# A change to a kernel

A Trainium2 kernel in raw Bass for eight cores. Each change is traced through the code before it is run; then its result is given, and at the end why.

## The inputs

From the reference program:

~~~python
kernel_name = 'mk_recurrent_d2_jaxref_r8_a1a90c'
~~~

The reference program's inputs, by name, type and shape, before any split over the cores:

~~~text
L0_attn_x: float32 [4, 1024, 128]
L0_attn_g1: float32 [128]
L0_attn_b1: float32 [128]
L0_attn_Wqkv_a: float32 [128, 384]
L0_attn_bqkv_a: float32 [384]
L0_attn_Wp_a: float32 [128, 128]
L0_attn_bp_a: float32 [128]
L0_attn_Wqkv_s: float32 [128, 384]
L0_attn_bqkv_s: float32 [384]
L0_attn_Wo_s: float32 [128, 128]
L0_attn_bo_s: float32 [128]
L0_attn_Wo: float32 [128, 128]
L0_attn_bo: float32 [128]
L0_attn_gm: float32 [128]
L0_attn_bm: float32 [128]
L0_attn_W1: float32 [128, 512]
L0_attn_b1m: float32 [512]
L0_attn_W2: float32 [512, 128]
L0_attn_b2m: float32 [128]
L0_ffn_W_fc: float32 [512, 128]
L0_ffn_ln_w: float32 [512]
L0_ffn_ln_b: float32 [512]
L0_ffn_W_proj: float32 [128, 512]
L1_attn_wq: float32 [1024, 128]
L1_attn_wk: float32 [1024, 128]
L1_attn_wv: float32 [1024, 128]
L1_attn_wo: float32 [128, 1024]
L1_ffn_w_gate: float32 [352, 128]
L1_ffn_w_up: float32 [352, 128]
L1_ffn_w_down: float32 [128, 352]
~~~

## The kernel

This version passes the check below. Parts that the changes do not touch are left out, as marked.

~~~python
from contextlib import ExitStack
import numpy as np
import concourse.bass as bass
from concourse import mybir
F32 = mybir.dt.float32
F32R = mybir.dt.float32r
BF16 = mybir.dt.bfloat16
I32 = mybir.dt.int32
ALU = mybir.AluOpType
ACT = mybir.ActivationFunctionType
X = mybir.AxisListType.X
NB, L, C = 1, 1024, 128
NCORES, NSEQ = 8, 4
P = 128
T = L // P
H0, E0 = 16, 8
# ... lines 17 to 19 left out
FF, FB = 512, 4
FI = 352
QB = 16
WIN_SCALE = float(np.float32(1) / np.sqrt(np.float32(E0)))
L1_SCALE = float(E1) ** -0.5
NEG = -1e30
LN_EPS = 1e-5
# ... lines 27 to 29 left out
W_QKVA, W_QKVS, W_PA, W_OS, W_O, W_1, W_2, W_FC, W_PROJ = 0, 384, 768, 896, 1024, 1152, 1664, 2176, 2688
W_N = 3200
V_G1, V_B1, V_BQA, V_BKA, V_BQS, V_BKS, V_BPA, V_BOS, V_GM, V_BM, V_B1M, V_LNW, V_LNB = (
    0, 1, 2, 3, 4, 5, 6, 7, 8, 9, 10, 14, 18)
V_N = 22
R_BV, R_BO, R_B2 = 0, 256, 384
R_N = 512
JOBS = (
    [("xaT", "a", 0), ("ka", "v", 1), ("qa", "v", 2), ("ks", "a", 3)]
    + [(f"KT{t}", "av"[t % 2], t) for t in range(4)]
# ... lines 40 to 55 stand in the diff
    def __call__(self, b, count):
        return self.sem, b * self.per_seq + (self.before + count)
TQ = T // 2
# ... lines 59 to 64 left out
NPAIR = H1 // 2
# ... lines 66 to 93 left out
VPAD = 24 + 32 * H0
RING = ring_order()
RING_AT = {use: at for at, use in enumerate(RING)}
RING_BANKS = (4, 5, 7)
T_ORDER = ((0, 1, 2, 4, 3), (1, 2, 0, 4, 3))
# ... lines 99 to 104 stand in the diff
            return ctx.enter_context(nc.sbuf_tensor(name, shape, dt))
        def sem(name):
            return ctx.enter_context(nc.semaphore(name))
        def sig(name, per_seq, before=0):
            return Signal(sem(name), per_seq, before)
        cst = sb("cst", [P, C_N])
        vec = sb("vec", [P, V_N])
        row = sb("row", [P, R_N])
        ident = cst[:, C_ID:C_ID + P]
# ... lines 114 to 118 left out
        sel = [cst[:, C_SELA:C_SELA + P], cst[:, C_SELB:C_SELB + P]]
        neg = sb("neg", [P, P])
        mhalf = sb("mhalf", [P, T])
# ... lines 122 to 125 left out
        bsum = sb("bsum", [P, 1])
# ... lines 127 to 130 left out
        xs = sb("xs", [P, T, C])
        xn = sb("xn", [P, T, C])
        xa = sb("xa", [P, T, C])
        tmp = sb("tmp", [P, T, C])
        st = sb("st", [P, 8, T])
        hst = sb("hst", [P, 5, T])
        xnT = sb("xnT", [P, L])
        xaT = sb("xaT", [P, L])
        wdT = xaT[:, TQ * P:TQ * P + 3 * P].rearrange("p (k n) -> p k n", k=3)
        sumT = sb("sumT", [P, L])
        x1 = sb("x1", [P, T, C])
        s0 = sb("s0", [P, T, C])
        gate = sb("gate", [P, T, C])
        xc = sumT[:, :].rearrange("p (t c) -> p t c", t=T)
# ... lines 145 to 174 left out
        with ExitStack() as layer0:
# ... lines 176 to 190 left out
            rdenT, qf, kf, z0, z1, z2, z3, zfree, ktok_, state_ = (work[:, k * L:(k + 1) * L] for k in range(10))
            ktok, state = (w.rearrange("p (t c) -> p t c", t=T) for w in (ktok_, state_))
            val = sb0("val", [P, T, 2 * C])
            winT = sb0("winT", [P, L])
            linT = sb0("linT", [P, L])
# ... lines 196 to 198 left out
            lin_rd = z3[:, :].rearrange("p (t h e) -> p t h e", t=T, e=E0)
            own_p = own_p + [linT[:, 0:GH * P].rearrange("p (j r) -> p j r", j=GH)]
        if True:
# ... lines 202 to 206 left out
            wqkT = sb1("wqkT", [P, 2, NPAIR, P])
# ... lines 208 to 220 left out
        oT = [hw_flat[:, k * 512:(k + 1) * 512] for k in range(2)] \
            + [w.rearrange("p t c -> p (t c)") for w in (xs[:, 0:TQ, :], xs[:, TQ:T, :])]
        rdT, xqT = (hw_flat[:, k * 512:(k + 1) * 512] for k in range(2, 4))
        xnq = xa[:, TQ:T, :]
        xdq = xa[:, 0:TQ, :]
        x1q = s0[:, 0:TQ, :]
        pair = [ctx.enter_context(nc.psum_tensor(f"pair{i}", [P, 2, 512], F32)) for i in range(4)]
        def flat(k):
# ... lines 229 to 240 stand in the diff
        row_in = sem("row_in")
        wts_in = sem("wts_in")
# ... lines 243 to 249 left out
        pool_const = sem("pool_const")
        filled = sig("filled", len(JOBS))
# ... lines 252 to 260 stand in the diff
        den_in = sig("denominator_products", 1)
        state_step = sig("state_step", T - 1)
# ... lines 263 to 273 left out
        kv_out = sig("kv_products", 2)
# ... lines 275 to 294 left out
        den_rec = sig("denominators_inverted", 1)
        den_wide = sig("denominators_spread", 1)
        rdl_full = sig("lin_rden_transposed", 2)
        rdl_out = sig("lin_rdenT_ready", 2)
# ... lines 299 to 306 stand in the diff
        g_full = sem("g_filled")
        g_ready = sem("g_ready")
# ... lines 309 to 335 left out
        fp4_abs = sem("fp4_abs_sign")
# ... lines 337 to 344 left out
        def drained(eng, b, name):
            k = JOB[name]
            eng.wait_ge(*(by_v if JOBS[k][1] == "v" else by_a)(b, drained_count(k)))
# ... lines 348 to 385 left out
        def _(sp):
            sp.dma_start(xs[:, :, :], x.rearrange("(t p) c -> p t c", p=P)).then_inc(x_in.sem, 16)
            sp.dma_start(wts[:, W_PA:W_N], wtab[:, W_PA:W_N]).then_inc(wts_in, 16)
# ... lines 389 to 394 left out
            drained(sp, 0, "QT3")
            sp.dma_start(hw[:, :, :, :], head_w).then_inc(hw_in, 16)
            sp.wait_ge(xb_ready.sem, 1)
            drained(sp, 0, "xnT")
# ... lines 399 to 401 left out
            sp.dma_start(xn[:, 6:8, :].rearrange("p t c -> p (t c)"), w_down[:, 0:2 * P]).then_inc(wstage_in, 16)
# ... lines 403 to 407 left out
        def _(pool):
            pool.memset(mhalf[:, :], -0.5).then_inc(pool_const, 1)
# ... lines 410 to 414 left out
            pool.wait_ge(pool_const, 5)
# ... lines 416 to 421 stand in the diff
            pool.tensor_scalar(wq, wq, WIN_SCALE, 0.0, ALU.mult, ALU.add).then_inc(wq_scaled, 1)
            rstd(0, 1, st[:, 5, :], st[:, 4, :])
            pool.wait_ge(set_v, 8)
            for k, w in enumerate((W_FC, W_PROJ)):
                m = wts[:, w:w + FF]
                above, below = ((linT, sumT)[k][:, n * FF:(n + 1) * FF] for n in range(2))
# ... lines 428 to 431 left out
            for b in range(NB):
                pool.wait_ge(row_in, 16)
                drained(pool, b, "xaT")
                pool.tensor_tensor(xa[:, :, :], xn[:, :, :], row[:, R_BO:R_BO + C].unsqueeze(1)
                                   .broadcast_to([P, T, C]), ALU.add).then_inc(xb_ready.sem, 1)
# ... lines 437 to 444 left out
                def pad_values(n):
                    if n == 0:
                        drained(pool, b, "v1")
# ... lines 448 to 454 left out
                def win_mask(u):
# ... lines 456 to 459 left out
                        pool.wait_ge(*win_pv(b, (u - 6) // 4 + 1))
# ... lines 461 to 470 stand in the diff
                def lin_values(n):
                    if n < 5:
                        pool.wait_ge(*win_pv(b, T - 1 if n < 2 else T))
                    else:
                        pool.wait_ge(*lin_pv(b, n - 4))
                    pool.tensor_copy(pad_heads(lin_pad[n % 5]), val[:, n, C:2 * C].rearrange("p (h e) -> p h e", e=E0))\
                        .then_inc(lin_padded.sem, 1)
                def lin_mask(n):
                    pool.wait_ge(*lin_raw(b, n + 1))
                    to = am[(4 * n + 3) % 8]
# ... lines 481 to 511 stand in the diff
                    fown[0] += 1
                    ins.then_inc(f_own, 1)
                    pool.wait_ge(f_own, fown[0])
                def own_blocks(dst, src):
                    flink(pool.tensor_scalar(tmp[:, 0:TQ, :], src[:, 0::2, :], pick[0], None, ALU.mult))
                    flink(pool.tensor_scalar(tmp[:, TQ:T, :], src[:, 1::2, :], pick[1], None, ALU.mult))
# ... lines 518 to 520 left out
                def fp4_step(part, n):
# ... lines 522 to 524 left out
                    b3 = lambda ap: ap.rearrange("p (n q) -> p n q", q=QB)
                    scale = lambda k: qsc[:, k, part * nb:part * nb + size // QB].unsqueeze(2)\
                        .broadcast_to([P, size // QB, QB])
                    if n == 0:
                        pool.wait_ge(fp4_abs, 2 * (part + 1))
# ... lines 530 to 535 left out
                    elif n < FP4_STEPS - 1:
# ... lines 537 to 543 left out
                        elif op == "step":
                            flink(pool.tensor_tensor(fy_, fy_, fz1[:, 0:size], ALU.add))
                        else:
                            flink(pool.tensor_scalar((fz0 if n == 3 else fz1)[:, 0:size], fa_, op, None, ALU.is_gt))
                    else:
                        dst = wdq if part == 0 else (
# ... lines 550 to 560 stand in the diff
                own_blocks(x1q, x1).then_inc(x1q_ready, 1)
# ... lines 562 to 565 left out
        def _(act):
            act.dma_start(vec[:, :], vtab).then_inc(vec_in, 16)
            act.dma_start(cst[:, :], ctab).then_inc(cst_in, 16)
            act.dma_start(wts[:, 0:W_PA], wtab[:, 0:W_PA]).then_inc(qkv_in, 16)
# ... lines 570 to 572 left out
            for dst, src, n in ((ident_b, C_ID, P), (causal_b, C_CAUS, 2 * P)):
                act.activation(dst[:, :], cst[:, src:src + n], ACT.Copy).then_inc(set_a, 1)
# ... lines 575 to 577 left out
            for k, reps_of in enumerate(((0, 1), (2, 3), (0, 2), (1, 3))):
                to = pick_rep[:, k, :, :].rearrange("p t (g r e) -> p t g r e", r=4, e=E0)
                for rep in reps_of:
                    act.activation(to[:, :, :, rep, :], id4, ACT.Copy).then_inc(reps, 1)
            for k, w in enumerate((W_FC, W_PROJ)):
                act.activation(gate[:, 4 * k:4 * k + 4, :].rearrange("p t c -> p (t c)"), wts[:, w:w + FF], ACT.Abs,
                               accum_out=rsum[:, k:k + 1]).then_inc(abs_sums, 1)
            act.wait_ge(set_v, 5)
            for b in range(NB):
                def full(name):
                    act.wait_ge(*filled(b, JOB[name] + 1))
                full("xaT")
                act.activation(xaT[:, :], jflat("xaT"), ACT.Identity, bias=vec[:, V_B1:V_B1 + 1],
                               scale=vec[:, V_G1:V_G1 + 1]).then_inc(by_a.sem, 1)
                def features(job, neg_part, pos_part, bias, minus_bias, scale):
# ... lines 593 to 595 left out
                    act.activation(pos_part[:, :], jflat(job), ACT.Relu, bias=bias, scale=scale).then_inc(by_a.sem, 1)
# ... lines 597 to 617 left out
                def win_exps(u):
# ... lines 619 to 622 left out
                    for j in range(GH):
                        h = GH * (u % 4) + j
                        ins = act.activation(pr[u % 3][:, j, :], S[:, j, P:2 * P], ACT.Exp,
                                             bias=nmx[:, u % 4, j:j + 1], accum_out=den[:, u // 4 % 2, h:h + 1])
                    ins.then_inc(win_exp.sem, 1)
                def win_rdenT(n):
# ... lines 629 to 631 left out
                    act.activation(rdT_w[:, :], bank(6)[:, 0:P], ACT.Copy).then_inc(win_rdT.sem, 1)
# ... lines 633 to 653 left out
                def lin_copy(n):
# ... lines 655 to 657 left out
                    elif n == 0:
# ... lines 659 to 704 stand in the diff
                    act.wait_ge(k_full, k_count(i, a))
                    act.activation(kT_hi[i % 2][:, a * 512:(a + 1) * 512], ring_bank("k", i, a), ACT.Copy)\
                       .then_inc(k_hi, 1)
                def q_hi_part(i):
                    act.wait_ge(q_full, i + 1)
                    act.activation(qT_hi[i % 2][:, :], ring_bank("q", i), ACT.Copy, scale=L1_SCALE).then_inc(q_hi, 1)
                def exp(i, n, h):
                    j = SLOTS[n]
                    act.wait_ge(s_max, (i * TQ + n) * 2 + h + 1)
                    act.activation(pb[2 * (i % 2) + h][:, P_AT[j]:P_AT[j] + WIDTH[j]], scores_of(j, h), ACT.Exp,
                                   bias=nm1[:, i % 2, h, j:j + 1], accum_out=dn1[:, i % 2, h, j:j + 1]).then_inc(s_exp, 1)
                def pt_part(p, g):
# ... lines 717 to 720 left out
                    act.activation(pt[n % NPT][0], ring_bank("t", p, g, 0), ACT.Copy).then_inc(t_a, 1)
# ... lines 722 to 725 left out
                def rdenT_part(p):
# ... lines 727 to 729 left out
                    act.activation(rdT, ring_bank("rd", p), ACT.Copy).then_inc(rT_ready, 1)
                def fp4_parts(part):
                    act.wait_ge(fp4_done, part)
                    if part == 1:
                        src, size = xnq.rearrange("p t n -> p (t n)"), TQ * C
                        act.wait_ge(xnq_ready, 1)
                    else:
                        src, size = hh[:, (part - 2) * 2:(part - 1) * 2, :].rearrange("p t n -> p (t n)"), HALF
                        act.wait_ge(x_by_v, 2 * (part - 1))
                    act.activation(fa[:, 0:size], src, ACT.Abs).then_inc(fp4_abs, 1)
# ... lines 740 to 814 left out
        def _(dve):
            own = [0]
            def bc(ap, n):
                return ap.unsqueeze(2).broadcast_to([P, ap.shape[1], n])
# ... lines 819 to 837 left out
            def center(link, b, k, src):
                for step in range(5):
                    center_step(link, src, step)
                dve.wait_ge(*rstd_out(b, k + 1))
# ... lines 842 to 880 left out
            for b in range(NB):
                own[0] = 0
                def link(ins):
                    own[0] += 1
                    ins.then_inc(v_own, 1)
                    dve.wait_ge(v_own, setup_steps + own[0])
                def full(name):
                    dve.wait_ge(*filled(b, JOB[name] + 1))
# ... lines 889 to 907 left out
                dve.tensor_copy(xnT[:, :], jflat("xnT")).then_inc(by_v.sem, 1)
# ... lines 909 to 947 left out
                for n in range(T + 1):
# ... lines 949 to 960 left out
                    if n == 6:
                        dve.wait_ge(*den_full(b, 1))
                        dve.tensor_scalar(z1[:, 0:P], bank(6)[:, 0:P], 1e-6, None, ALU.add).then_inc(den_out.sem, 1)
# ... lines 964 to 972 left out
                    if n == 6:
                        dve.wait_ge(*den_out(b, 1))
                        dve.reciprocal(z1[:, P:2 * P], z1[:, 0:P]).then_inc(den_rec.sem, 1)
# ... lines 976 to 983 left out
                def lin_norm(n):
# ... lines 985 to 988 left out
                    dve.tensor_tensor(linT[:, at], bank(6 + n % 2)[:, 0:P], rdenT[:, at], ALU.mult).then_inc(lin_out.sem, 1)
                for n in range(T + 1):
# ... lines 991 to 994 left out
                        lin_norm(n - 1)
# ... lines 996 to 1031 stand in the diff
                    dve.tensor_tensor(kT_lo[i % 2][:, at], ring_bank("k", i, a), kT_hi[i % 2][:, at], ALU.subtract)\
                       .then_inc(k_lo, 1)
# ... lines 1034 to 1037 left out
                def row_max(i, n, h):
                    j = SLOTS[n]
                    dve.wait_ge(s_full, (i * TQ + n) * 2 + h + 1)
                    dve.tensor_reduce(nm1[:, i % 2, h, j:j + 1], scores_of(j, h), X, ALU.max, negate=True).then_inc(s_max, 1)
                def row_rden(p):
# ... lines 1043 to 1046 left out
                    dve.tensor_copy(rd_wide, rd1[:, :, :].rearrange("p h j -> p j h").unsqueeze(3)
                                    .broadcast_to([P, TQ, 2, E1])).then_inc(r_ready, 1)
# ... lines 1049 to 1054 left out
                def out_part(p):
# ... lines 1056 to 1059 left out
                    dve.tensor_tensor(oT[p % 4], bank(6), rdT, ALU.mult).then_inc(o_ready, 1)
# ... lines 1061 to 1132 left out
                last = ring_bank("out", 1).rearrange("p (t c) -> p t c", t=TQ)
                link(dve.tensor_tensor(tmp[:, 0:TQ, :], last, gate[:, 0:TQ, :], ALU.mult))
                dve.tensor_tensor(xdq, tmp[:, 0:TQ, :], resid, ALU.add).then_inc(ready, 1)
        @block.tensor
        def _(pe):
            def mm(o, lhsT, rhs, start=True, stop=True, **kw):
                return pe.matmul(o, lhsT, rhs, start=start, stop=stop, **kw)
            pe.wait_ge(cst_in, 16)
            pe.wait_ge(pool_const, 5)
            pe.wait_ge(abs_sums, 2)
# ... lines 1143 to 1150 stand in the diff
                def transpose_tiles(name, src):
                    begin(name)
                    for t in range(T):
                        ins = pe.transpose(jtiles(name)[:, t, :], src[:, t, :], ident)
                    end(ins)
                def wide(name, lhsT, rhs):
                    begin(name)
                    for a in range(2):
                        ins = mm(jflat(name)[:, a * 512:(a + 1) * 512], lhsT, rhs[:, a * 512:(a + 1) * 512])
                    end(ins)
                pe.wait_ge(*xn_ready(b, 2))
                transpose_tiles("xaT", xa)
                drained(pe, b, "xaT")
# ... lines 1164 to 1177 left out
                drained(pe, b, "ka")
# ... lines 1179 to 1181 left out
                drained(pe, b, "qa")
                for t in range(4):
                    replicate(f"QT{t}", t, 0, qa_hi, qa_lo)
                transpose_tiles("xnT", xn)
# ... lines 1186 to 1299 left out
                def lin_values(n):
                    o = bank(6 + n % 2)
                    if n == 0:
                        pe.wait_ge(*rdl_out(b, 2))
                    elif n == 1:
# ... lines 1305 to 1313 stand in the diff
                    pe.wait_ge(*lin_own(b, n + 1))
                    for j in range(GH):
                        for g in range(4):
                            ins = mm(o[32 * g:32 * g + 32, 0:P], pad_window(lin_pad[n % 5], GH * g + j),
                                     am[(4 * n + g) % 8][:, j, :], start=(n == 0 and j == 0), stop=(j == GH - 1),
                                     skip_group_check=True)
                    ins.then_inc(lin_pv.sem, 1)
                def hidden(t):
                    if t >= 2:
                        pe.wait_ge(*fc_gelu(b, t - 1))
                    elif t == 0:
# ... lines 1325 to 1330 stand in the diff
                    for t in range(2 * n, min(2 * n + 2, T)):
# ... lines 1332 to 1391 stand in the diff
                    return ring_bank(*use)
                def proj_k(i, a):
                    mm(take("k", i, a), wqkT[:, 1, i, :], xnT[:, a * 512:(a + 1) * 512]).then_inc(k_full, 1)
                def proj_q(i):
                    mm(take("q", i), wqkT[:, 0, i, :], xqT).then_inc(q_full, 1)
                def scores(i, *slots):
# ... lines 1398 to 1470 left out
                def ffn(name):
# ... lines 1472 to 1490 left out
                    elif name[0] in "gu":
# ... lines 1492 to 1494 left out
                        ins = mm(o[:, 0:FI], xaT[:, t * P:(t + 1) * P], wgT[:, "gu".index(name[0]), :])
                    else:
                        k = int(name[3])
                        n = min(P, FI - k * P)
                        pe.wait_ge(fp4_done, 4)
# ... lines 1500 to 1512 stand in the diff
                for i in range(NPAIR + 2):
# ... lines 1514 to 1590 left out
        tri, full = (f > p) * np.float32(NEG), np.full((P, P), np.float32(NEG))
# ... lines 1592 to 1612 left out
~~~

## The check

Each version is built for the chip and then run in the instruction-level simulator with its race detector on. The run must end, and the outputs must be finite and agree with the reference within bounds. A version can fail by a data race, a semaphore race, a deadlock, NaN or inf, wrong values, a read of memory that it has not written, or a refusal by the build. The simulator fills memory that was never written with NaN and refuses most reads of bytes that still belong to an earlier tile. The race detector takes semaphore waits and drains, with what follows from them, as order. Queue order serves between TensorE's matmuls and transposes, except in the row-tile case below; on another engine it does not order a compute instruction's write after an earlier compute instruction's read, whatever the distance. It also counts as data races, when nothing orders them, two engines on one PSUM bank and 32-partition quadrant, reads included; two matmuls from different row tiles of one tiling mode into one bank and quadrant; and two Pool instructions in which different Q7 cores both read or both write the same 16 partitions, the cores being counted from each operand's start partition. A wait on an engine's compute instruction covers its earlier compute instructions. Most reads of SBUF or PSUM bytes last written under another tensor's name are refused, padding included.

## Change 1, to the kernel above

~~~diff
--- before.py
+++ after.py
@@ -40,16 +40,23 @@
     + [("qs", "a", 0)]
     + [(f"QT{t}", "av"[t % 2], (t + 1) % 4) for t in range(4)]
     + [("xnT", "v", 1), ("v0", "v", 3), ("v1", "v", 2),
-     ("sumT", "a", 0), ("fT_0", "a", 1), ("mixed", "v", 2), ("fT_1", "a", 3), ("fT_2", "a", 0), ("fT_3", "a", 1),
-     ("ffn", "a", 3), ("hT", "a", 2)]
-    + [(f"w1_{f}", "a", (0, 1, 3, 2)[f]) for f in range(FB)] + [("mlp", "v", 0)]
-    + [("x1T", "v", 2)]
+     ("sumT0", "a", "b4"), ("mixed0", "v", "b0"), ("sumT1", "a", "b5")]
+    + [("fT_00", "a", "b1"), ("fT_10", "a", "b2"), ("mixed1", "v", "b3"), ("fT_20", "a", "b6"), ("fT_30", "a", "b7")]
+    + [(f"fT_{f}1", "a", ("b1", "b2", "b6", "b7")[f]) for f in range(FB)]
+    + [("ffn0", "a", "b4"), ("ffn1", "a", "b5"), ("hT0", "a", "b0"), ("hT1", "a", "b3")]
+    + [(f"w1_{f}0", "a", ("b1", "b2", "b6", "b7")[f]) for f in range(FB)]
+    + [(f"w1_{f}1", "a", ("b4", "b5", "b1", "b2")[f]) for f in range(FB)]
+    + [("mlp0", "v", "b0"), ("mlp1", "v", "b3"), ("x1T0", "a", "b0"), ("x1T1", "a", "b3")]
 )
 JOB = {name: k for k, (name, _, _) in enumerate(JOBS)}
 def drained_count(k):
     return sum(1 for _, e, _ in JOBS[:k + 1] if e == JOBS[k][1])
-def before_on_pair(k):
-    return max((i for i in range(k) if JOBS[i][2] == JOBS[k][2]), default=None)
+def banks_of(k):
+    where = JOBS[k][2]
+    return (int(where[1]),) if isinstance(where, str) else (2 * where, 2 * where + 1)
+def before_on_banks(k):
+    last = {max((i for i in range(k) if n in banks_of(i)), default=None) for n in banks_of(k)}
+    return sorted(last - {None})
 class Signal:
     def __init__(self, sem, per_seq, before=0):
         self.sem, self.per_seq, self.before = sem, per_seq, before
@@ -99,6 +106,7 @@
 HALF = TQ // 2 * FI
 WN = 2 * 3 * P + FI
 FP4_STEPS = 18
+FP4_BEFORE = 7
 def program(nc, x, head_w, wv_t, wo_t, wtab, vtab, rtab, ctab, w_gate, w_up, w_down, out):
     with ExitStack() as ctx:
         def sb(name, shape, dt=F32):
@@ -229,12 +237,13 @@
             return pair[k][:, :, :].rearrange("p a n -> p (a n)")
         def tiles(k):
             return flat(k).rearrange("p (t n) -> p t n", n=P)
-        def jflat(name):
-            return flat(JOBS[JOB[name]][2])
-        def jtiles(name):
-            return tiles(JOBS[JOB[name]][2])
         def bank(n):
             return pair[n // 2][:, n % 2, :]
+        def jflat(name):
+            where = JOBS[JOB[name]][2]
+            return bank(int(where[1])) if isinstance(where, str) else flat(where)
+        def jtiles(name):
+            return jflat(name).rearrange("p (t n) -> p t n", n=P)
         vec_in = sem("vec_in")
         cst_in = sem("cst_in")
         qkv_in = sem("qkv_in")
@@ -252,9 +261,11 @@
         by_v = sig("drained_by_vector", sum(e == "v" for _, e, _ in JOBS))
         by_a = sig("drained_by_scalar", sum(e == "a" for _, e, _ in JOBS))
         v_own = sem("v_own")
-        stat_in = sig("stat_in", 5)
-        rstd_out = sig("rstd_out", 5)
-        xn_ready = sig("xn_ready", 5)
+        stat_in = sig("stat_in", 7)
+        rstd_out = sig("rstd_out", 7)
+        xn_ready = sig("xn_ready", 6)
+        ln_mean = sig("ln_mean", 4)
+        ln_sq = sig("ln_squares", 4)
         feat_neg = sig("feat_neg", 2)
         feat_exp = sig("feat_exp", 2)
         feat = sig("features", 2)
@@ -299,8 +310,9 @@
         lin_out = sig("lin_out", T)
         fc_full = sig("fc_filled", T)
         fc_gelu = sig("fc_gelu", T)
-        hid_mean = sig("hid_mean", 1)
+        hid_mean = sig("hid_mean", 4)
         hid_sq = sig("hid_squares", 1)
+        hid_shift = sig("hid_shift", 1)
         hid_norm = sig("hid_norm", T)
         xq_full = sem("xq_filled")
         xq_ready = sem("xq_ready")
@@ -416,6 +428,10 @@
             def rstd(b, k, dst, src):
                 pool.wait_ge(*stat_in(b, k + 1))
                 pool.tensor_tensor(dst, src, mhalf[:, :], ALU.pow).then_inc(rstd_out.sem, 1)
+            def rstd_half(k, a):
+                at = slice(4 * a, 4 * a + 4)
+                pool.wait_ge(*stat_in(0, k + 1))
+                pool.tensor_tensor(st[:, 3, at], st[:, 2, at], mhalf[:, 0:4], ALU.pow).then_inc(rstd_out.sem, 1)
             rstd(0, 0, st[:, 3, :], st[:, 2, :])
             pool.wait_ge(qkv_in, 16)
             wq = wts[:, W_QKVA:W_QKVA + C]
@@ -461,10 +477,11 @@
                     pool.tensor_tensor(own_p[u % 6], whole[u % 6],
                                        cst[:, C_KLE:C_KLE + P].unsqueeze(1).broadcast_to([P, GH, P]), ALU.mult)\
                         .then_inc(win_own.sem, 1)
-                def state_sums():
-                    pool.wait_ge(*kv_out(b, 2))
-                    pool.tensor_copy(state[:, 1, :], tmp[:, 0, :]).then_inc(state_step.sem, 1)
-                    for n in range(2, T):
+                def state_sum(n):
+                    if n == 1:
+                        pool.wait_ge(*kv_out(b, 2))
+                        pool.tensor_copy(state[:, 1, :], tmp[:, 0, :]).then_inc(state_step.sem, 1)
+                    else:
                         pool.wait_ge(*state_step(b, n - 1))
                         pool.tensor_tensor(state[:, n, :], state[:, n - 1, :], tmp[:, n - 1, :], ALU.add)\
                             .then_inc(state_step.sem, 1)
@@ -481,31 +498,35 @@
                     pool.tensor_tensor(to, to, cst[:, C_KLE:C_KLE + P].unsqueeze(1).broadcast_to([P, GH, P]), ALU.mult)\
                         .then_inc(lin_own.sem, 1)
                 for n in range(T + 1):
-                    if n == T - 1:
-                        pool.wait_ge(*den_rec(b, 1))
-                        pool.tensor_copy(lin_rd, z1[:, P:2 * P].rearrange("p (t h) -> p t h", h=H0).unsqueeze(3)
-                                         .broadcast_to([P, T, H0, E0])).then_inc(den_wide.sem, 1)
                     if n < T:
                         pad_values(n)
                     for u in range(4 * n - 3, 4 * n + 1):
                         if 0 <= u < 4 * T:
                             win_mask(u)
+                        if u == 4 * (T - 1) - 3:
+                            pool.wait_ge(*den_rec(b, 1))
+                            pool.tensor_copy(lin_rd, z1[:, P:2 * P].rearrange("p (t h) -> p t h", h=H0).unsqueeze(3)
+                                             .broadcast_to([P, T, H0, E0])).then_inc(den_wide.sem, 1)
                     if 2 <= n < T:
                         mask_queries(n - 2)
                     if n == 5:
                         pool.wait_ge(*scan_out(b, 1))
                         pool.tensor_tensor(z2[:, :], z0[:, :], qf[:, :], ALU.mult).then_inc(den_in.sem, 1)
-                    if n == 6:
-                        state_sums()
                 for n in range(5):
                     lin_values(n)
+                state_sum(1)
                 for n in range(T):
                     lin_mask(n)
+                    if n + 2 < T:
+                        state_sum(n + 2)
                     if n < 2:
                         mask_queries(n + 6)
-                    if n + 5 < T:
-                        lin_values(n + 5)
-                rstd(b, 2, hst[:, 4, :], hst[:, 3, :])
+                    if 5 <= n + 4 < T:
+                        lin_values(n + 4)
+                    if n == 5:
+                        rstd(b, 2, hst[:, 4, :], hst[:, 3, :])
+                for a in range(2):
+                    rstd_half(3 + a, a)
                 pick = [cst[:, C_PICK + k:C_PICK + k + 1] for k in range(2)]
                 fown = [0]
                 def flink(ins):
@@ -550,11 +571,10 @@
                             xdq if part == 1 else hh[:, (part - 2) * 2:(part - 1) * 2, :]).rearrange("p t n -> p (t n)")
                         pool.tensor_tensor(dst, fy_, fs_, ALU.mult).then_inc(fp4_done, 1)
                 for n in range(FP4_STEPS):
-                    if n == 3:
-                        rstd(b, 3, st[:, 3, :], st[:, 2, :])
-                    if n == 10:
-                        rstd(b, 4, st[:, 3, :], st[:, 2, :])
-                        pool.wait_ge(*xn_ready(b, 4))
+                    if n == FP4_BEFORE:
+                        for a in range(2):
+                            rstd_half(5 + a, a)
+                        pool.wait_ge(*xn_ready(b, 6))
                         own_blocks(xnq, xn).then_inc(xnq_ready, 1)
                         pool.wait_ge(xnq_ready, 1)
                     fp4_step(0, n)
@@ -659,46 +679,84 @@
                         act.wait_ge(*win_pv(b, T))
                     act.activation(am[(4 * n + 3) % 8].rearrange("p j r -> p (j r)"), bank(3), ACT.Copy)\
                        .then_inc(lin_raw.sem, 1)
+                def hidden_squares(t):
+                    ins = act.activation(h_sq[t], hid[:, t, :], ACT.Square, bias=hst[:, 1, t:t + 1],
+                                         accum_out=hst[:, 2, t:t + 1])
+                    if t == T - 1:
+                        ins.then_inc(hid_sq.sem, 1)
+                def hidden_norm(t):
+                    act.activation(hid[:, t, :], hid[:, t, :], ACT.Identity, bias=hst[:, 0, t:t + 1],
+                                   scale=hst[:, 4, t:t + 1]).then_inc(hid_norm.sem, 1)
+                def drain_sumT(a):
+                    full(f"sumT{a}")
+                    act.activation(sumT[:, a * 512:(a + 1) * 512], jflat(f"sumT{a}"), ACT.Identity, bias=bsum[:, 0:1])\
+                       .then_inc(by_a.sem, 1)
                 for n in range(T):
                     lin_copy(n)
                     for t in range(2 * n, min(2 * n + 2, T)):
                         act.wait_ge(*fc_full(b, t + 1))
                         act.activation(hid[:, t, :], bank(4 + t % 2), ACT.Gelu, accum_out=hst[:, 0, t:t + 1])\
                            .then_inc(fc_gelu.sem, 1)
-                    if n == 5:
-                        act.wait_ge(*hid_mean(b, 1))
-                    if n >= 5:
-                        for t in range(3 * (n - 5), min(3 * (n - 4), T)):
-                            ins = act.activation(h_sq[t], hid[:, t, :], ACT.Square, bias=hst[:, 1, t:t + 1],
-                                                 accum_out=hst[:, 2, t:t + 1])
-                ins.then_inc(hid_sq.sem, 1)
-                def drain_fT(f):
-                    full(f"fT_{f}")
-                    act.activation(hidT[:, f, :], jflat(f"fT_{f}"), ACT.Identity,
+                    if 1 <= n < 5:
+                        act.wait_ge(*hid_mean(b, n))
+                        for t in range(2 * n - 2, 2 * n):
+                            hidden_squares(t)
+                    if n == 6:
+                        act.wait_ge(*hid_shift(b, 1))
+                        drain_sumT(0)
+                    if n >= 6:
+                        for t in range(4 * (n - 6), 4 * (n - 5)):
+                            hidden_norm(t)
+                def drain_fT(f, a):
+                    full(f"fT_{f}{a}")
+                    act.activation(hidT[:, f, a * 512:(a + 1) * 512], jflat(f"fT_{f}{a}"), ACT.Identity,
                                    bias=vec[:, V_LNB + f:V_LNB + f + 1],
                                    scale=vec[:, V_LNW + f:V_LNW + f + 1]).then_inc(by_a.sem, 1)
-                full("sumT")
-                act.activation(sumT[:, :], jflat("sumT"), ACT.Identity, bias=bsum[:, 0:1]).then_inc(by_a.sem, 1)
+                def ln_squares(k, src):
+                    act.wait_ge(*ln_mean(b, k + 1))
+                    for t in range(4 * (k % 2), 4 * (k % 2) + 4):
+                        ins = act.activation(tmp[:, t, :], src[:, t, :], ACT.Square, bias=st[:, 1, t:t + 1],
+                                             accum_out=st[:, 6, t:t + 1])
+                    ins.then_inc(ln_sq.sem, 1)
+                drain_sumT(1)
+                ln_squares(0, s0)
+                for f in range(FB):
+                    drain_fT(f, 0)
+                ln_squares(1, s0)
+                for f in range(FB):
+                    drain_fT(f, 1)
                 act.wait_ge(wstage_in, 16 * 6)
                 for dst, func in ((fa, ACT.Abs), (fs, ACT.Sign)):
                     for src, at in wstage:
                         ins = act.activation(dst[:, at], src, func)
                     ins.then_inc(fp4_abs, 1)
-                for f in range(FB):
-                    drain_fT(f)
-                full("ffn")
-                act.activation(gate[:, :, :], jtiles("ffn"), ACT.Silu).then_inc(by_a.sem, 1)
-                full("hT")
-                act.activation(xaT[:, :], jflat("hT"), ACT.Identity, bias=vec[:, V_BM:V_BM + 1],
-                               scale=vec[:, V_GM:V_GM + 1]).then_inc(by_a.sem, 1)
-                for f in range(FB):
-                    full(f"w1_{f}")
-                    act.activation(h1T[:, f, :], jflat(f"w1_{f}"), ACT.Gelu,
-                                   bias=vec[:, V_B1M + f:V_B1M + f + 1]).then_inc(by_a.sem, 1)
-                for n, at in enumerate((2, 3, 6, 7)):
+                for a in range(2):
+                    full(f"ffn{a}")
+                    act.activation(gate[:, 4 * a:4 * a + 4, :], jtiles(f"ffn{a}"), ACT.Silu).then_inc(by_a.sem, 1)
+                for a in range(2):
+                    full(f"hT{a}")
+                    act.activation(xaT[:, a * 512:(a + 1) * 512], jflat(f"hT{a}"), ACT.Identity,
+                                   bias=vec[:, V_BM:V_BM + 1], scale=vec[:, V_GM:V_GM + 1]).then_inc(by_a.sem, 1)
+                for a in range(2):
+                    for f in range(FB):
+                        full(f"w1_{f}{a}")
+                        act.activation(h1T[:, f, a * 512:(a + 1) * 512], jflat(f"w1_{f}{a}"), ACT.Gelu,
+                                       bias=vec[:, V_B1M + f:V_B1M + f + 1]).then_inc(by_a.sem, 1)
+                def weights_part(n):
                     act.wait_ge(g_full, n + 1)
-                    act.activation(wqkT[:, n // 2, 4 * (n % 2):4 * (n % 2) + 4, :].rearrange("p h c -> p (h c)"), bank(at),
-                                   ACT.Copy).then_inc(g_ready, 1)
+                    act.activation(wqkT[:, n // 2, 4 * (n % 2):4 * (n % 2) + 4, :].rearrange("p h c -> p (h c)"),
+                                   bank((1, 2, 6, 7)[n]), ACT.Copy).then_inc(g_ready, 1)
+                def drain_x1T(a):
+                    full(f"x1T{a}")
+                    act.activation(xnT[:, a * 512:(a + 1) * 512], jflat(f"x1T{a}"), ACT.Copy).then_inc(by_a.sem, 1)
+                ln_squares(2, x1)
+                weights_part(0)
+                weights_part(1)
+                ln_squares(3, x1)
+                weights_part(2)
+                weights_part(3)
+                drain_x1T(0)
+                drain_x1T(1)
                 act.wait_ge(xq_full, 1)
                 act.activation(xqT, bank(6), ACT.Copy).then_inc(xq_ready, 1)
                 def k_hi_part(i, a):
@@ -996,36 +1054,71 @@
                     if n == 2:
                         dve.wait_ge(wstage_in, 16 * 6)
                         fp4_scales(link, 0, xn[:, :, :], wdn_rest[:, :].unsqueeze(1))
+                    if 1 <= n < 5:
+                        at = slice(2 * n - 2, 2 * n)
+                        dve.wait_ge(*fc_gelu(b, 2 * n))
+                        dve.tensor_scalar(hst[:, 1, at], hst[:, 0, at], -1.0 / FF, None, ALU.mult)\
+                           .then_inc(hid_mean.sem, 1)
                     if n == 5:
-                        dve.wait_ge(*fc_gelu(b, T))
-                        dve.tensor_scalar(hst[:, 1, :], hst[:, 0, :], -1.0 / FF, None, ALU.mult)\
-                           .then_inc(hid_mean.sem, 1)
-                dve.wait_ge(*hid_sq(b, 1))
-                dve.tensor_scalar(hst[:, 3, :], hst[:, 2, :], 1.0 / FF, LN_EPS, ALU.mult, ALU.add)\
-                   .then_inc(stat_in.sem, 1)
-                dve.wait_ge(*rstd_out(b, 3))
-                for t in range(T):
-                    dve.tensor_scalar(hid[:, t, :], hid[:, t, :], hst[:, 1, t:t + 1], hst[:, 4, t:t + 1],
-                                      ALU.add, ALU.mult).then_inc(hid_norm.sem, 1)
-                full("mixed")
+                        dve.wait_ge(*hid_sq(b, 1))
+                        dve.tensor_scalar(hst[:, 3, :], hst[:, 2, :], 1.0 / FF, LN_EPS, ALU.mult, ALU.add)\
+                           .then_inc(stat_in.sem, 1)
+                    if n == 6:
+                        dve.wait_ge(*rstd_out(b, 3))
+                        dve.tensor_tensor(hst[:, 0, :], hst[:, 1, :], hst[:, 4, :], ALU.mult).then_inc(hid_shift.sem, 1)
+                def half_of(a):
+                    return slice(4 * a, 4 * a + 4)
+                def ln_mean_part(src, a):
+                    at = half_of(a)
+                    link(dve.tensor_reduce(st[:, 0, at], src[:, at, :], X, ALU.add))
+                    dve.tensor_scalar(st[:, 1, at], st[:, 0, at], -1.0 / C, None, ALU.mult).then_inc(ln_mean.sem, 1)
+                def ln_var_part(k, a):
+                    at = half_of(a)
+                    dve.wait_ge(*ln_sq(b, k + 1))
+                    dve.tensor_scalar(st[:, 2, at], st[:, 6, at], 1.0 / C, LN_EPS, ALU.mult, ALU.add)\
+                       .then_inc(stat_in.sem, 1)
+                def ln_norm_part(k, dst, src, a):
+                    dve.wait_ge(*rstd_out(b, 4 + k))
+                    for t in range(4 * a, 4 * a + 4):
+                        ins = dve.tensor_scalar(dst[:, t, :], src[:, t, :], st[:, 1, t:t + 1], st[:, 3, t:t + 1],
+                                                ALU.add, ALU.mult)
+                    ins.then_inc(xn_ready.sem, 1)
+                def mixed_part(a):
+                    at = half_of(a)
+                    full(f"mixed{a}")
+                    dve.tensor_tensor(s0[:, at, :], jtiles(f"mixed{a}"), xa[:, at, :], ALU.add).then_inc(by_v.sem, 1)
+                    drained(dve, b, f"mixed{a}")
+                    ln_mean_part(s0, a)
+                def gated_part(a):
+                    at = half_of(a)
+                    drained(dve, b, f"ffn{a}")
+                    link(dve.tensor_tensor(tmp[:, at, :], s0[:, at, :], gate[:, at, :], ALU.mult))
+                    link(dve.tensor_tensor(s0[:, at, :], tmp[:, at, :], xs[:, at, :], ALU.add))
+                def mlp_part(a):
+                    at = half_of(a)
+                    full(f"mlp{a}")
+                    dve.tensor_tensor(tmp[:, at, :], jtiles(f"mlp{a}"), gate[:, at, :], ALU.mult).then_inc(by_v.sem, 1)
+                    drained(dve, b, f"mlp{a}")
+                    link(dve.tensor_tensor(x1[:, at, :], tmp[:, at, :], s0[:, at, :], ALU.add))
+                    ln_mean_part(x1, a)
                 dve.wait_ge(*xb_ready(b, 1))
-                dve.tensor_tensor(s0[:, :, :], jtiles("mixed"), xa[:, :, :], ALU.add).then_inc(by_v.sem, 1)
-                drained(dve, b, "mixed")
-                center(link, b, 3, s0[:, :, :])
-                dve.tensor_tensor(xa[:, :, :], xc[:, :, :], bc(st[:, 3, :], C), ALU.mult).then_inc(xn_ready.sem, 1)
+                mixed_part(0)
+                mixed_part(1)
+                ln_var_part(0, 0)
+                ln_var_part(1, 1)
+                ln_norm_part(0, xa, s0, 0)
+                ln_norm_part(1, xa, s0, 1)
+                dve.wait_ge(*xn_ready(b, 4))
                 link(dve.tensor_tensor(s0[:, :, :], s0[:, :, :], bcm(row[:, R_B2:R_B2 + C], T), ALU.add))
-                drained(dve, b, "ffn")
-                link(dve.tensor_tensor(tmp[:, :, :], s0[:, :, :], gate[:, :, :], ALU.mult))
-                link(dve.tensor_tensor(s0[:, :, :], tmp[:, :, :], xs[:, :, :], ALU.add))
-                full("mlp")
-                dve.tensor_tensor(tmp[:, :, :], jtiles("mlp"), gate[:, :, :], ALU.mult).then_inc(by_v.sem, 1)
-                drained(dve, b, "mlp")
-                link(dve.tensor_tensor(x1[:, :, :], tmp[:, :, :], s0[:, :, :], ALU.add))
-                center(link, b, 4, x1[:, :, :])
-                dve.tensor_tensor(xn[:, :, :], xc[:, :, :], bc(st[:, 3, :], C), ALU.mult).then_inc(xn_ready.sem, 1)
-                dve.wait_ge(*xn_ready(b, 4))
-                full("x1T")
-                dve.tensor_copy(xnT[:, :], jflat("x1T")).then_inc(by_v.sem, 1)
+                gated_part(0)
+                gated_part(1)
+                dve.wait_ge(fp4_abs, 2)
+                mlp_part(0)
+                ln_var_part(2, 0)
+                mlp_part(1)
+                ln_norm_part(2, xn, x1, 0)
+                ln_var_part(3, 1)
+                ln_norm_part(3, xn, x1, 1)
                 def k_lo_part(i, a):
                     dve.wait_ge(k_hi, k_count(i, a))
                     at = slice(a * 512, (a + 1) * 512)
@@ -1143,8 +1236,7 @@
             mm(bank(7)[:, 0:2], ones[:, :], rsum[:, :]).then_inc(set_pe, 1)
             for b in range(NB):
                 def begin(name):
-                    k = before_on_pair(JOB[name])
-                    if k is not None:
+                    for k in before_on_banks(JOB[name]):
                         drained(pe, b, JOBS[k][0])
                 def end(ins):
                     ins.then_inc(filled.sem, 1)
@@ -1305,9 +1397,8 @@
                         pe.wait_ge(*win_out(b, T))
                     else:
                         pe.wait_ge(*lin_out(b, n - 1))
-                    if n == 1:
-                        pe.wait_ge(*state_step(b, T - 1))
                     if n:
+                        pe.wait_ge(*state_step(b, n))
                         mm(o[:, 0:P], state[:, n, :], qf[:, n * P:(n + 1) * P], stop=False, skip_group_check=True)
                     pe.wait_ge(*lin_padded(b, n + 1))
                     pe.wait_ge(*lin_am(b, 3 * n + 3))
@@ -1325,6 +1416,12 @@
                         pe.wait_ge(tern_ready, 2)
                         drained(pe, b, "xnT")
                     mm(bank(4 + t % 2), xnT[:, t * P:(t + 1) * P], wfc).then_inc(fc_full.sem, 1)
+                def projected(a):
+                    begin(f"sumT{a}")
+                    pe.wait_ge(*lin_out(b, 4 * a + 4))
+                    at = slice(a * 512, (a + 1) * 512)
+                    mm(jflat(f"sumT{a}"), wts[:, W_PA:W_PA + C], winT[:, at], stop=False)
+                    end(mm(jflat(f"sumT{a}"), wts[:, W_OS:W_OS + C], linT[:, at], start=False))
                 for n in range(T + 1):
                     if n < T:
                         lin_products(n)
@@ -1332,60 +1429,75 @@
                         hidden(t)
                     if n:
                         lin_values(n - 1)
-                pe.wait_ge(*lin_out(b, T))
-                begin("sumT")
+                    if n == 6:
+                        pe.wait_ge(*fc_gelu(b, T))
+                        projected(0)
+                def mixed(a):
+                    begin(f"mixed{a}")
+                    drained(pe, b, f"sumT{a}")
+                    for t in range(4 * a, 4 * a + 4):
+                        ins = mm(jtiles(f"mixed{a}")[:, t % 4, :], sumT[:, t * P:(t + 1) * P], wts[:, W_O:W_O + C])
+                    end(ins)
+                def transpose_hidden(f, a):
+                    begin(f"fT_{f}{a}")
+                    pe.wait_ge(*hid_norm(b, 4 * a + 4))
+                    for t in range(4 * a, 4 * a + 4):
+                        ins = pe.transpose(jtiles(f"fT_{f}{a}")[:, t % 4, :], hid[:, t, f * P:(f + 1) * P], ident)
+                    end(ins)
+                def hidden_out(a):
+                    begin(f"ffn{a}")
+                    drained(pe, b, f"fT_3{a}")
+                    for t in range(4 * a, 4 * a + 4):
+                        for f in range(FB):
+                            ins = mm(jtiles(f"ffn{a}")[:, t % 4, :], hidT[:, f, t * P:(t + 1) * P], wproj[:, f, :],
+                                     start=(f == 0), stop=(f == FB - 1))
+                    end(ins)
+                def transpose_half(name, a, src, normed):
+                    begin(f"{name}{a}")
+                    pe.wait_ge(*xn_ready(b, normed))
+                    for t in range(4 * a, 4 * a + 4):
+                        ins = pe.transpose(jtiles(f"{name}{a}")[:, t % 4, :], src[:, t, :], ident)
+                    end(ins)
+                def mlp_in(f, a):
+                    begin(f"w1_{f}{a}")
+                    drained(pe, b, f"hT{a}")
+                    end(mm(jflat(f"w1_{f}{a}"), wts[:, W_1 + f * P:W_1 + (f + 1) * P], xaT[:, a * 512:(a + 1) * 512]))
+                def mlp_out(a):
+                    begin(f"mlp{a}")
+                    drained(pe, b, f"w1_3{a}")
+                    for t in range(4 * a, 4 * a + 4):
+                        for f in range(FB):
+                            ins = mm(jtiles(f"mlp{a}")[:, t % 4, :], h1T[:, f, t * P:(t + 1) * P],
+                                     wts[:, W_2 + f * P:W_2 + (f + 1) * P], start=(f == 0), stop=(f == FB - 1))
+                    end(ins)
+                mixed(0)
+                projected(1)
+                transpose_hidden(0, 0)
+                transpose_hidden(1, 0)
+                mixed(1)
+                transpose_hidden(2, 0)
+                transpose_hidden(3, 0)
+                for f in range(FB):
+                    transpose_hidden(f, 1)
+                hidden_out(0)
+                hidden_out(1)
+                transpose_half("hT", 0, xa, 3)
+                transpose_half("hT", 1, xa, 4)
                 for a in range(2):
-                    at = slice(a * 512, (a + 1) * 512)
-                    o = jflat("sumT")[:, at]
-                    mm(o, wts[:, W_PA:W_PA + C], winT[:, at], stop=False)
-                    ins = mm(o, wts[:, W_OS:W_OS + C], linT[:, at], start=False)
-                end(ins)
-                def transpose_hidden(f):
-                    begin(f"fT_{f}")
-                    for t in range(T):
-                        ins = pe.transpose(jtiles(f"fT_{f}")[:, t, :], hid[:, t, f * P:(f + 1) * P], ident)
-                    end(ins)
-                pe.wait_ge(*hid_norm(b, T))
-                transpose_hidden(0)
-                begin("mixed")
-                drained(pe, b, "sumT")
-                for t in range(T):
-                    ins = mm(jtiles("mixed")[:, t, :], sumT[:, t * P:(t + 1) * P], wts[:, W_O:W_O + C])
-                end(ins)
-                for f in range(1, FB):
-                    transpose_hidden(f)
-                begin("ffn")
-                drained(pe, b, "fT_3")
-                for t in range(T):
                     for f in range(FB):
-                        ins = mm(jtiles("ffn")[:, t, :], hidT[:, f, t * P:(t + 1) * P], wproj[:, f, :],
-                                 start=(f == 0), stop=(f == FB - 1))
-                end(ins)
-                pe.wait_ge(*xn_ready(b, 3))
-                transpose_tiles("hT", xa)
-                drained(pe, b, "hT")
-                for f in range(FB):
-                    wide(f"w1_{f}", wts[:, W_1 + f * P:W_1 + (f + 1) * P], xaT)
-                begin("mlp")
-                drained(pe, b, "w1_3")
-                for t in range(T):
-                    for f in range(FB):
-                        ins = mm(jtiles("mlp")[:, t, :], h1T[:, f, t * P:(t + 1) * P],
-                                 wts[:, W_2 + f * P:W_2 + (f + 1) * P], start=(f == 0), stop=(f == FB - 1))
-                end(ins)
+                        mlp_in(f, a)
+                mlp_out(0)
+                mlp_out(1)
                 pe.wait_ge(hw_in, 16 * 4)
-                for n, at in enumerate((2, 3, 6, 7)):
+                for n, at in enumerate((1, 2, 6, 7)):
                     for k in range(4):
                         at_p = 4 * (n % 2) + k
                         ins = pe.transpose(bank(at)[:, k * P:(k + 1) * P], hw[:, at_p, n // 2, :], ident)
                     ins.then_inc(g_full, 1)
-                pe.wait_ge(*xn_ready(b, 4))
-                pe.wait_ge(g_ready, 4)
-                transpose_tiles("x1T", xn)
                 def take(*use):
                     at = RING_AT[use]
                     if at < 3:
-                        drained(pe, b, "x1T")
+                        drained(pe, b, f"x1T{min(at, 1)}")
                         pe.wait_ge(g_ready, 4)
                     else:
                         pe.wait_ge(*ring_released(RING[at - 3]))
@@ -1500,13 +1612,18 @@
                         for t in range(TQ):
                             ins = pe.transpose(o[0:n, t * P:(t + 1) * P], hh[:, t, k * P:k * P + n], ident)
                     ins.then_inc(x_full, 1)
-                drained(pe, b, "x1T")
+                def select_queries(*slots):
+                    for j in slots:
+                        for k in range(2):
+                            ins = mm(bank(6)[:, j * P:(j + 1) * P], xn[:, 2 * j + k, :], sel[k], start=(k == 0), stop=(k == 1))
+                    return ins
+                transpose_half("x1T", 0, xn, 5)
+                pe.wait_ge(g_ready, 4)
+                select_queries(0, 1)
                 proj_k(0, 0)
+                transpose_half("x1T", 1, xn, 6)
+                select_queries(2, 3).then_inc(xq_full, 1)
                 proj_k(0, 1)
-                for j in range(TQ):
-                    for k in range(2):
-                        ins = mm(bank(6)[:, j * P:(j + 1) * P], xn[:, 2 * j + k, :], sel[k], start=(k == 0), stop=(k == 1))
-                ins.then_inc(xq_full, 1)
                 pe.wait_ge(xq_ready, 1)
                 proj_q(0)
                 pe.wait_ge(set_a, 2)
~~~

### Trace

1. The diff in order.
 - JOBS: post-lin jobs become halves on single banks ("b4", "b0", and so on). `before_on_banks` replaces `before_on_pair`; `jflat`/`jtiles` accept a bank.
 - Signals: `stat_in` and `rstd_out` 7, `xn_ready` 6, new `ln_mean`, `ln_sq`, `hid_shift`, `hid_mean` 4.
 - Pool: `rstd_half`; `state_sum(n)` spread over the lin loop; the `lin_rd` spread moves to u = 25; hidden rstd at n = 5; `FP4_BEFORE` = 7.
 - ACT: squares at n = 1..4, norm at n = 6 and 7, `drain_sumT(0)` at n = 6, half drains, `ln_squares` into `tmp`, weights from banks 1, 2, 6, 7, x1T drains.
 - DVE: statistics per half, norm, gated and mlp parts.
 - PE: `state_step(b, n)`, `projected(0)` at n = 6, half jobs, query selection split.

2. Do the counters agree with JOBS order? PE fills sumT0, mixed0, sumT1, fT_00, fT_10, mixed1, fT_20, fT_30, fT_01..fT_31, ffn0, ffn1, hT0, hT1, w1_00..w1_30, w1_01..w1_31, mlp0, mlp1, x1T0, x1T1. JOBS lists the same sequence. ACT drains sumT0, sumT1, fT, ffn, hT, w1, x1T in the order of the "a" entries; DVE drains mixed0, mixed1, mlp0, mlp1. Each wait's count names its own job.

3. Can `projected(0)` collide in bank 4? At n = 6 `hidden` has finished and `pe.wait_ge(*fc_gelu(b, T))` covers the Gelu reads of banks 4 and 5. `lin_out` 4 covers linT columns 0..511; `win_out(T)` was waited at n = 1. `lin_values` uses banks 6 and 7. Closed by the `fc_gelu` wait.

4. Are the lin banks free when mixed0 takes bank 0? `lin_values(7)`, earlier in PE order, waits `lin_am` 24 and `lin_own` 8; the latter follows `lin_raw` 8, ACT's last read of bank 3. That covers banks 0..3 so far as the printed waits show. fT_20 and fT_30 take banks 6 and 7 after `projected(1)` waited `lin_out` 8, the last DVE read. The Trainium skill's PSUM page makes any two engines on one bank and quadrant an error, so these waits are needed, and they are present.

5. Later bank reuse: w1_01 and w1_11 take b4 and b5 after ffn; w1_21 and w1_31 take b1 and b2 after w1_00 and w1_10, through `begin`. Weight transposes use 1, 2, 6, 7 without `begin`, but `mlp_out(1)` waited `drained w1_31`, whose ACT count covers every w1 drain. Bank 6 queries follow `g_ready` 4. Ring banks 4 and 5 were drained with w1; bank 7 waits `g_ready`. Scores on other banks follow `proj_q`, whose `take` at position 2 waits x1T1. Closed.

6. Does the hidden statistic loop deadlock? ACT n = 0 raises `fc_gelu` to 2; DVE n = 1 raises `hid_mean` to 1; ACT n = 1 issues Gelu 2 and 3 before waiting on it. At n = 4, `hid_mean` 4 needs `fc_gelu` 8, raised at ACT n = 3. `hid_sq` follows at ACT n = 4; DVE n = 5 raises `stat_in` to 3. Pool n = 5 reaches its rstd after `lin_mask(5)`, which needs `lin_raw` 6 from ACT n = 5, not behind the rstd. DVE n = 6 then gives `hid_shift`; ACT n = 6 has already copied `lin_copy(6)`. PE's `projected(0)` needs no ACT work beyond Gelu, so sumT0 fills and ACT goes on to n = 7. No cycle.

7. Does Pool's reordering starve PE? `state_sum(1)` precedes `lin_mask(0)`; `state_sum(n + 2)` follows `lin_mask(n)`, so step 7 comes at n = 5. PE `lin_values(2)` needs step 2, after `lin_mask(0)`. Pool `lin_values(5)` at n = 1 waits `lin_pv` 1, which needs `lin_own` 1; at n = 3 value 7 waits `lin_pv` 3, which needs `lin_own` 3. All are already given. The moved `lin_rd` write waits `den_rec`, raised by DVE n = 6, before Pool's u = 26.

8. Is `hst[:, 0]` overwritten under a reader? DVE's reads at n = 1..4 signal `hid_mean`, ACT waits it, then `hid_sq` returns to DVE before the write. In-place norm of `hid` by ACT follows `hid_shift`, which follows `hid_sq`, so ACT's own square reads are ordered too. With shift = -mean·rstd, `scale*x + bias` equals the old (x - mean)·rstd.

9. Is `tmp` safe when ACT writes squares? Pool reads `tmp` in `state_sum` until step 7; PE waits that step before `lin_values(7)`, then mixed0, then DVE `ln_mean` 1, then ACT. For x1, `ln_mean` 3 follows the linked x1 add that read `tmp`. Pool's `own_blocks(xnq, xn)` writes `tmp` after `xn_ready` 6, behind `ln_sq` 4. Closed.

10. Is `st` safe across halves and rounds? `ln_var_part` raises `stat_in` to 4, 5, 6, 7 in order; Pool answers 4..7; `ln_norm_part(k)` waits 4 + k. Second-round writes of `st[:, 0]` and `st[:, 1]` come after DVE waits `xn_ready` 4, which covers its own reads, and after `ln_sq` for ACT's. `st[:, 6]` is rewritten by ACT after `ln_mean` 3, later than DVE's reading. `st[:, 2]` is rewritten after the earlier `rstd_out`. The s0 in-place add also stands behind `xn_ready` 4.

11. Does `xn` still hold staged weights when normalised? ACT reads them for Abs and Sign; `dve.wait_ge(fp4_abs, 2)` precedes the mlp parts and norms. DVE's gate reads follow `drained ffn0/1`. Pool's fp4 steps 0..6 need `fp4_abs`, raised before ffn, and `fp4_scale`, raised by DVE at n = 2, so the halves at step 7 are reached.

12. Two matters rest on left-out lines: where `h_sq[t]` lives, now written from n = 1 rather than n = 5, and whether any lin buffer or other scratch shares `sumT` or `tmp` in the widened windows. The printed lines show no such overlap and no verdict is drawn from them.

13. Query selection: slots 0 and 1 read xn tiles 0..3 after `xn_ready` 5, slots 2 and 3 read 4..7 after 6. `start=True` clears bits only, and slots 0 and 1 are complete by then. `proj_k(0, 0)` reads xnT columns 0..511 after x1T0's drain; the next takes wait x1T1.

14. Forecast: the counts, banks and cross-engine chains close. The riskiest new access is ACT's squares into `tmp` beside Pool's later `state_sum` reads, closed by `pe.wait_ge(*state_step(b, n))` ahead of mixed0. The residue is the unseen place of `h_sq`. A pass is expected.

Verdict before the run: it passes the check (chance of passing: 73 in 100).

### Result

The version passed the check.

## Why change 1 passed

A near version deadlocked:

~~~text
DeadlockException: Deadlock detected!
simulate(): machine quiescent with 32 timeline(s) still parked — deadlock:
  core 0 I-1605: parked on SemWait { wait: SyncWait { sync_type: semaphore, id: 156, ant_name: Some("lin_pv"), wait_mode: sem_ge_imm, wait_value: Some(2), wait_reg: None }, receive_overhead_ns: 7 }
  core 0 I-251: parked on SemWait { wait: SyncWait { sync_type: semaphore, id: 156, ant_name: Some("lin_pv"), wait_mode: sem_ge_imm, wait_value: Some(2), wait_reg: None }, receive_overhead_ns: 35 }
[cut]
~~~

From that version to this one:

~~~diff
--- before.py
+++ after.py
@@ -522,6 +522,6 @@
                     if n < 2:
                         mask_queries(n + 6)
-                    if n + 5 < T:
-                        lin_values(n + 5)
+                    if 5 <= n + 4 < T:
+                        lin_values(n + 4)
                     if n == 5:
                         rstd(b, 2, hst[:, 4, :], hst[:, 3, :])
@@ -1398,7 +1398,6 @@
                     else:
                         pe.wait_ge(*lin_out(b, n - 1))
-                    if n == 1:
-                        pe.wait_ge(*state_step(b, T - 1))
                     if n:
+                        pe.wait_ge(*state_step(b, n))
                         mm(o[:, 0:P], state[:, n, :], qf[:, n * P:(n + 1) * P], stop=False, skip_group_check=True)
                     pe.wait_ge(*lin_padded(b, n + 1))
~~~

The easiest place to break is Pool's linear loop, where `state_sum(n + 2)` now runs between the masks instead of all seven state steps finishing first. Step 7 of the state comes only in Pool's trip n = 5.

The near version kept `pe.wait_ge(*state_step(b, T - 1))` in PE's `lin_values(1)`, so PE wanted step 7 before its second product. Pool's trip 1 had made steps up to 3 and then reached `lin_values(6)`, which waits `lin_pv(b, 2)`. Only PE's `lin_values(1)` raises that count, so each waited for the other. The message shows two instructions parked on `lin_pv` value 2; one is likely Pool's, though the message does not name engines.

In this version `pe.wait_ge(*state_step(b, n))` asks only for the step whose state is read. Pool's wait in trip n is for `lin_pv` n, in trips 1 to 3. That needs PE's `lin_values(n - 1)`, hence step n - 1, `lin_own` n and `lin_padded` n, all issued earlier by Pool.

The other hunk, `if 5 <= n + 4 < T:`, moves Pool's wait one trip later. Alone it would not help: in trip 2 Pool would wait `lin_pv` 2 with step 4 made while PE wanted 7 (not run). The deciding rule, that a wait needs its increment ahead of any wait on itself, comes from the code.

On a chip. No chip run of this version is shown, and a pass in the simulator leaves that open.

The trace in hindsight. The forecast was right. Step 7 decided it: its counts for `state_sum` and `lin_pv` recount correctly.

Step 6 has one false reason: "needs no ACT work beyond Gelu". `projected(0)` waits `lin_out` 4, which rests on `lin_own` 4, `lin_raw` 4 and so ACT's `lin_copy(3)`; `lin_values(5)` ahead of it on PE needs `lin_raw` 6. ACT has issued both before its `sumT0` wait in trip 6, so no cycle follows.

Step 5's "position 2" for `proj_q` rests on the left-out `ring_order`, and step 4 on left-out reads of banks 0 to 3. The result settles step 12's doubt for the simulator: no race was reported over `h_sq` or shared scratch.

To carry over. When a producer's steps are interleaved into a loop that also waits on the consumer, check, for each wait of the producer on the consumer, that the consumer's waits ahead of the increment it needs ask for no later step than the producer has issued by then.
